# A change to a kernel

A Trainium2 kernel in raw Bass. Each change is traced through the code before it is run; then its result is given, and at the end why.

## The inputs

From the reference program:

~~~python
kernel_name = 'mk_vit_tower_cls_d1_tok_img256_84b0ac'
~~~

The reference program's inputs, by name, type and shape:

~~~text
x: float32 [16, 512, 512, 1]
cls_tok: float32 [1, 1, 256]
L0_tok_pos_emb: float32 [4096, 64]
L0_tok_dense_w: float32 [256, 256]
L0_tok_dense_b: float32 [256]
L0_attn_W_Q: float32 [256, 256]
L0_attn_W_K: float32 [256, 256]
L0_attn_W_V: float32 [256, 256]
L0_ffn_router_w: float32 [8, 256]
L0_ffn_w1: float32 [8, 256, 256]
L0_ffn_b1: float32 [8, 256]
L0_ffn_w2: float32 [8, 256, 256]
L0_ffn_b2: float32 [8, 256]
~~~

## The kernel

This version passes the check below. Parts that the changes do not touch are left out, as marked.

~~~python
from contextlib import ExitStack
import numpy as np
import concourse.bass as bass
from concourse import mybir
F32 = mybir.dt.float32
F32R = mybir.dt.float32r
U32 = mybir.dt.uint32
I32 = mybir.dt.int32
BF16 = mybir.dt.bfloat16
ALU = mybir.AluOpType
ACT = mybir.ActivationFunctionType
AX = mybir.AxisListType
P = 128
IMG, PATCH = 512, 16
B = 16
D = 256
KC = D // P
S = (IMG // PATCH) ** 2
TILES = 4
W = TILES * P
NJ = S // W
NB = B * NJ
E = 8
GAMMA = 0.96875
DECAY = GAMMA ** P
EPS = 1e-5
TOKENS = B * (S + 1)
REC = D + 16
AT_SHARE, AT_ROW = D, D + E
REGION = TOKENS + W
DUMMY = E
NX = (2 * TOKENS + E * (W - 1)) // W
STEPS = 4
NX = -(-NX // STEPS) * STEPS
MIN_X = -(-2 * TOKENS // W)
MOST = -(-TOKENS // W)
SCATTERS = 16 * 2 * TILES
ADDS = 16 * TILES
PADS = 16 * (NX - MIN_X + 1 + E)
def vit_kernel(nc, x_fm, pos_fm, dense_w, dense_b, cls_rows, wq, wk, wv, router_fm, w1, b1_fm, w2, b2,
               rope, mask, ident, iota, before, rows, cls_row, pad_row, starts, steps, numbers, adds_before, out):
    assert NX - MOST > 0
    records = nc.dram_tensor("records", [E * REGION + NX * W, REC], F32, kind="Internal").ap()
    top = ExitStack()
    with top:
        def sem(name):
            return top.enter_context(nc.semaphore(name))
        def wait(eng, s, value):
            if not isinstance(value, int) or value > 0:
                eng.wait_ge(s, value)
        def sb(name, shape, dt=F32):
            return top.enter_context(nc.sbuf_tensor(name, shape, dt))
        pair = [top.enter_context(nc.psum_tensor(f"pair{n}", [P, 2, 512], F32)) for n in range(4)]
# ... lines 54 to 67 left out
def phase1(nc, sem, wait, pair, raw, expert_of, record_of, pad, ident_sb, scattered, cls_scattered, pads_stored,
# ... lines 69 to 72 left out
    with ctx:
        def sb(name, shape, dt=F32):
            return ctx.enter_context(nc.sbuf_tensor(name, shape, dt))
# ... lines 76 to 170 left out
        normed = [sem(f"normed{n}") for n in range(2)]
        at_mm, a_hi_done, a_lo_done = sem("at_mm"), sem("a_hi_done"), sem("a_lo_done")
        q_mm, k_mm, v_mm = sem("q_mm"), sem("k_mm"), sem("v_mm")
        rope_mult, rope_done = sem("rope_mult"), sem("rope_done")
        v_done = sem("v_done")
        s_mm, p_done = sem("s_mm"), sem("p_done")
        kt_mm, kt_done = sem("kt_mm"), sem("kt_done")
        dz_mm, z_done = sem("dz_mm"), sem("z_done")
        o_mm, h1_done = sem("o_mm"), sem("h1_done")
        r_done = sem("r_done")
        nt_mm, nt_done = sem("nt_mm"), sem("nt_done")
        lg_mm, lg_done = sem("lg_mm"), sem("lg_done")
        top_done, idx_done = sem("top_done"), sem("idx_done")
        below_done, expo_done = sem("below_done"), sem("expo_done")
        route = sem("route")
        rank_mm, placed = sem("rank_mm"), sem("placed")
        place_steps = sem("place_steps")
        row_done, begun, pad_done = sem("row_done"), sem("begun"), sem("pad_done")
        table = sem("table")
        raw_loaded = sem("raw_loaded")
        cls_mm, cls_qkv, cls_state = sem("cls_mm"), sem("cls_qkv"), sem("cls_state")
        cls_score, split_hi = sem("cls_score"), sem("split_hi")
        r_stored = [sem(f"r_stored{j}") for j in range(NJ)]
        cls_stored = sem("cls_stored")
        apart = sem("apart")
        EARLY, LATE = 8 * 16, 12 * 16
        ROUTE = 13
        PLACE = 5
        def parity(j, d):
            return (j + d) % NJ
        def image(i, j, d):
            return i + (j + d) // NJ
        def lives(i, j, d):
            return not isinstance(i, int) or 0 <= NJ * i + j + d < NB
        def own(i, j, d=0):
            return NJ * i + j + d + 1
        def both(i, j, d=0):
            return own(i, j, d) + 1
        def states_through(i, j, d=0):
            last = NJ * TILES - 1
            return last * image(i, j, d) + (last if parity(j, d) == NJ - 1 else TILES * (parity(j, d) + 1))
        def state_tiles(j):
            return range(TILES - 1 if j == NJ - 1 else TILES)
        def wait_apart(eng, s, count):
            eng.wait_ge(s, count)
            eng.sem_inc(apart, 1)
        def first_turn(i, j):
            return isinstance(i, int) and i == j == 0
        def schedule(eng, turn):
            for i in range(2):
                for j in range(NJ):
                    turn(i, j)
            with eng.Fori(2, B - 1) as i:
                for j in range(NJ):
                    turn(i, j)
            for i in (B - 1, B):
                for j in range(NJ):
                    turn(i, j)
        block = ctx.enter_context(nc.Block())
        @block.sync
        def _(sp):
            early = ((h0[:, 1, 0, :], cls_rows), (dense_sb, dense_w.rearrange("(k p) n -> p k n", p=P)),
                     (pos_sb, pos_fm), (ident_sb[:, :], ident),
                     (qkv_sb[:, 0, :, :], wq.rearrange("(k p) n -> p k n", p=P)),
                     (qkv_sb[:, 1, :, :], wk.rearrange("(k p) n -> p k n", p=P)),
                     (qkv_sb[:, 2, :, :], wv.rearrange("(k p) n -> p k n", p=P)), (bias_sb[:, :], dense_b))
            late = ((router_sb[:, :, :], router_fm), (rows_sb[:, :, :], rows), (cls_row_sb[:, :], cls_row),
                    (pad_row_sb[:, :], pad_row), (starts_sb[:, :], starts), (iota_sb[:, :], iota),
                    (before_sb[:, :, :], before), (rope_sb[:, :, :, :], rope), (mask_sb[:, :], mask),
                    (steps_sb[:, :], steps), (numbers_sb[:, :], numbers), (adds_before_sb[:, :], adds_before))
            def load_x(i, j):
                wait(sp, x_hi_done, own(i, j, -1))
                wait(sp, x_lo_done, own(i, j, -1))
                sp.dma_start(x_sb[:, :, :], x_fm[bass.ds(NJ * i + j, 1)].rearrange("a p k t -> (a p) k t"))\
                    .then_inc(x_loaded, 16)
            def store_r(i, j):
                sp.wait_ge(r_done, both(i, j))
                sp.dma_start(out[bass.ds(i * (S + 1) + 1 + j * W, W)].rearrange("(c p) n -> p c n", p=P),
                             r_sb[:, j, :, :]).then_inc(r_stored[j], 16)
            for dst, src in early:
                sp.dma_start(dst, src).then_inc(early_loaded, 16)
            load_x(0, 0)
            for dst, src in late:
                sp.dma_start(dst, src).then_inc(loaded, 16)
            load_x(0, 1)
            sp.wait_ge(pad_done, 2)
            for b in range(NX - MIN_X):
                sp.dma_start(records[E * REGION + b * W:E * REGION + (b + 1) * W].rearrange("(p c) n -> p c n", p=P),
                             pad[:, :, :]).then_inc(pads_stored, 16)
            sp.dma_start(out[TOKENS:TOKENS + W].rearrange("(p c) n -> p c n", p=P), pad[:, :, 0:D]).then_inc(pads_stored, 16)
            for e in range(E):
                for m, w in enumerate((w1, w2)):
                    sp.dma_start(raw[:, e, m, :, :], w[e].rearrange("(k p) n -> p k n", p=P)).then_inc(raw_loaded, 16)
            sp.wait_ge(r_done, 1)
            sp.dma_start(out[0:TOKENS].rearrange("(b s) n -> b s n", b=B)[:, 0, :], r_sb[0:B, 1, 0, :])\
                .then_inc(cls_stored, 16)
            def turn(i, j):
                if lives(i, j, 2):
                    load_x(image(i, j, 2), j)
                if lives(i, j, -1):
                    store_r(image(i, j, -1), parity(j, -1))
            schedule(sp, turn)
            sp.wait_ge(table, 2)
            for e in range(E):
                end = nc.values_load(end_of[0:1, e:e + 1], engines=[sp.engine], min_val=e * REGION,
                                     max_val=e * REGION + TOKENS)
                sp.dma_start(records[bass.ds(end, W)].rearrange("(p c) n -> p c n", p=P), pad[:, :, :])\
                    .then_inc(pads_stored, 16)
            sp.wait_ge(cls_stored, 16)
            sp.wait_ge(raw_loaded, 16 * 2 * E)
            for j in range(NJ):
                sp.wait_ge(r_stored[j], 16 * B)
        @block.tensor
        def _(pe):
            def split_product(dst, x, w, x_stationary):
                passes = [(k, a, b) for k in range(KC) for a, b in ((0, 1), (1, 0), (0, 0))]
                for n, (k, a, b) in enumerate(passes):
                    lhs, rhs = (x[a](k), w[b](k)) if x_stationary else (w[b](k), x[a](k))
                    mm = pe.matmul(dst, lhs, rhs, start=(n == 0), stop=(n == len(passes) - 1))
                return mm
            def half_bank(buf, c, width=D):
                return buf[:, c // 2, (c % 2) * D:(c % 2) * D + width]
            def transpose_tiles(src, dst, ready, base, tiles, done):
                for k in range(KC):
                    for c in range(tiles):
                        if k == 0:
                            pe.wait_ge(ready, base + c + 1)
                        mm = pe.transpose(dst[:, k, c * P:(c + 1) * P], src[:, c, k * P:(k + 1) * P], ident_sb[:, :])
                    mm.then_inc(done, 1)
            def project(i, j):
                pe.wait_ge(x_hi_done, own(i, j))
                pe.wait_ge(x_lo_done, own(i, j))
                wait(pe, rope_mult, 2 * own(i, j, -1))
                for c in range(TILES):
                    x = [lambda k, half=half: half[:, k, c * P:(c + 1) * P] for half in (x_hi, x_lo)]
                    w = [lambda k, half=half: half[:, k, :] for half in (dense_hi, dense_lo)]
                    mm = split_product(half_bank(pair[0], c), x, w, True)
                    if c % 2:
                        mm.then_inc(h0_mm, 1)
            def transpose_a(i, j):
                wait(pe, h1_done, 2 * both(i, j, -2))
                transpose_tiles(a_sb, pair[3], normed[0], TILES * own(i, j, -1) + 1, TILES, at_mm)
            def qkv(i, j):
                pe.wait_ge(a_hi_done, 2 * both(i, j))
                pe.wait_ge(a_lo_done, 2 * both(i, j))
                x = (lambda k: a_hi[:, k, :]), (lambda k: a_lo[:, k, :])
                for m, dst, done in ((1, pair[1], k_mm), (0, pair[0], q_mm)):
                    if m == 1:
                        wait(pe, z_done, states_through(i, j, -2) + 2 if lives(i, j, -1) else 0)
                    else:
                        pe.wait_ge(lg_done, both(i, j, -2) if lives(i, j, -2) else 1)
                        pe.wait_ge(h0_done, 2 * own(i, j))
                    for f in range(KC):
                        w = [lambda k, half=half: half[:, m, k, f * P:(f + 1) * P] for half in (qkv_hi, qkv_lo)]
                        split_product(dst[:, f, :], x, w, False).then_inc(done, 1)
                wait(pe, z_done, states_through(i, j, -1))
                for c in range(TILES):
                    x = [lambda k, half=half: half[:, k, c * P:(c + 1) * P] for half in (a_hi, a_lo)]
                    w = [lambda k, half=half: half[:, 2, k, :] for half in (qkv_hi, qkv_lo)]
                    mm = split_product(half_bank(pair[2], c), x, w, True)
                    if c % 2:
                        mm.then_inc(v_mm, 1)
            def scores(i, j):
                pe.wait_ge(rope_done, 2 * own(i, j))
                for c in range(TILES):
                    for k in range(KC):
                        mm = pe.matmul(pair[1][:, 0, c * P:(c + 1) * P], k_sb[:, k, c * P:(c + 1) * P],
                                       q_sb[:, j, k, c * P:(c + 1) * P], start=(k == 0), stop=(k == KC - 1))
                mm.then_inc(s_mm, 1)
                pe.wait_ge(v_done, 2 * own(i, j))
                for c in range(TILES):
                    for k in range(KC):
                        mm = pe.transpose(pair[2][:, c // 2, (c % 2) * D + k * P:(c % 2) * D + (k + 1) * P],
                                          k_sb[:, k, c * P:(c + 1) * P], ident_sb[:, :])
                    if c % 2:
                        mm.then_inc(kt_mm, 1)
            def state_steps(i, j):
                pe.wait_ge(p_done, own(i, j))
                pe.wait_ge(placed, both(i, j, -2))
                for c in state_tiles(j):
                    if c % 2 == 0:
                        pe.wait_ge(kt_done, 2 * own(i, j, -1) + 1 + c // 2)
                    for k in range(KC):
                        mm = pe.matmul(pair[1 + c // 2][:, c % 2, k * D:(k + 1) * D],
                                       kt_sb[:, c, k * P:(k + 1) * P], v_sb[:, j, c, :], start=True, stop=True)
                    mm.then_inc(dz_mm, 1)
            def retention(i, j):
                pe.wait_ge(p_done, own(i, j))
                for c in range(TILES):
                    if c > 0 or j > 0:
                        pe.wait_ge(z_done, states_through(i, j, -1) + c)
                    for k in range(KC):
                        pe.matmul(half_bank(pair[3], c), q_sb[:, j, k, c * P:(c + 1) * P],
                                  z_sb[:, j * TILES + c, k, :], start=(k == 0), stop=False)
                    mm = pe.matmul(half_bank(pair[3], c), p_sb[:, c, :], v_sb[:, j, c, :], start=False, stop=True)
                    if c % 2:
                        mm.then_inc(o_mm, 1)
            def transpose_n(i, j):
                if lives(i, j, 2):
                    pe.wait_ge(h0_done, 2 * own(i, j, 2))
                else:
                    pe.wait_ge(rope_mult, 2 * NB)
                    pe.wait_ge(nt_done, 2 * both(i, j, -1))
                transpose_tiles(rec[:, j, :, :], pair[0], normed[1], TILES * own(i, j, -1) + 1, TILES, nt_mm)
            def logits(src, tiles):
                for c in range(tiles):
                    for k in range(KC):
                        mm = pe.matmul(pair[0][:, 0, c * E:(c + 1) * E], src[:, k, c * P:(c + 1) * P],
                                       router_sb[:, k, :], start=(k == 0), stop=(k == KC - 1))
                mm.then_inc(lg_mm, 1)
            def ranks(parts):
                dst = pair[1][:, 1, 0:(TILES + 1) * E]
                pe.matmul(dst[:, 0:TILES * E], before_bf[0:parts, 0, :],
                          taken[0:parts, :, :].rearrange("p c e -> p (c e)"), start=True, stop=False)
                for c in range(TILES - 1):
                    later = TILES - 1 - c
                    pe.matmul(dst[:, (c + 1) * E:TILES * E].rearrange("p (c e) -> p c e", e=E),
                              before_bf[0:parts, 1, :], taken[0:parts, c:c + 1, :].to_broadcast([parts, later, E]),
                              start=False, stop=(c == TILES - 2))
                for c in range(TILES):
                    mm = pe.matmul(dst[:, TILES * E:], before_bf[0:parts, 1, :], taken[0:parts, c, :],
                                   start=(c == 0), stop=(c == TILES - 1))
                mm.then_inc(rank_mm, 1)
# ... lines 394 to 406 left out
            pe.wait_ge(a_hi_done, 2)
            pe.wait_ge(a_lo_done, 2)
            pe.wait_ge(posw_done, 1)
            for m in range(3):
                x = [lambda k, half=half: half[:, k, 0:P] for half in (a_hi, a_lo)]
                w = [lambda k, half=half: half[:, m, k, :] for half in (qkv_hi, qkv_lo)]
                mm = split_product(half_bank(pair[2], m), x, w, True)
            mm.then_inc(cls_mm, 1)
            pe.wait_ge(cls_qkv, 3)
# ... lines 416 to 426 left out
            def turn(i, j):
# ... lines 428 to 431 left out
                if lives(i, j, 1):
                    project(image(i, j, 1), parity(j, 1))
                if first_turn(i, j):
                    pe.wait_ge(route, ROUTE)
                    pe.wait_ge(rope_mult, 1)
                    ranks(B)
                if lives(i, j, -2):
                    pe.wait_ge(route, ROUTE * both(i, j, -2))
                    pe.wait_ge(placed, both(i, j, -3))
                    if lives(i, j, 0):
                        pe.wait_ge(rope_mult, 2 * own(i, j) - 1)
                    else:
                        pe.wait_ge(z_done, (NJ * TILES - 1) * B)
                    ranks(P)
                if lives(i, j, 0):
# ... lines 447 to 453 left out
                if lives(i, j, -1):
                    pe.wait_ge(nt_done, 2 * both(i, j, -1))
                    logits(nt_sb[:, parity(j, -1), :, :], TILES)
            schedule(pe, turn)
        @block.scalar
        def _(act):
            def copy_banks(dst, src, need, count, done):
                for m in range(2):
                    act.wait_ge(need, count + m + 1)
                    act.activation(dst(m), src[:, m, :], ACT.Copy).then_inc(done, 1)
            def high_x(i, j):
                act.wait_ge(x_loaded, 16 * own(i, j))
                wait(act, h0_mm, 2 * own(i, j, -1))
                wait(act, x_lo_done, own(i, j, -1))
                act.activation(x_hi[:, :, :], x_sb[:, :, :], ACT.Copy).then_inc(x_hi_done, 1)
            def split_a(i, j):
                wait(act, v_mm, 2 * own(i, j, -1))
                copy_banks(lambda m: a_hi[:, m, :], pair[3], at_mm, 2 * both(i, j, -1), a_hi_done)
            def copy_v(i, j):
                wait(act, o_mm, 2 * own(i, j, -2))
                copy_banks(lambda m: v_sb[:, j, 2 * m:2 * m + 2, :].rearrange("p c n -> p (c n)"), pair[2], v_mm,
                           2 * own(i, j, -1), v_done)
            def copy_kt(i, j):
                wait(act, dz_mm, states_through(i, j, -1))
                copy_banks(lambda m: kt_sb[:, 2 * m:2 * m + 2, :].rearrange("p c n -> p (c n)"), pair[2], kt_mm,
                           2 * own(i, j, -1), kt_done)
            def copy_n(i, j):
                wait(act, lg_mm, both(i, j, -2))
                copy_banks(lambda m: nt_sb[:, j, m, :], pair[0], nt_mm, 2 * both(i, j, -1), nt_done)
            def exps(tiles, turn_no):
                act.wait_ge(below_done, turn_no + 1)
                act.activation(expo[:, 0:tiles, :], below[:, 0:tiles, :], ACT.Exp).then_inc(expo_done, 1)
# ... lines 486 to 503 left out
            def turn(i, j):
                if lives(i, j, 0):
                    copy_v(i, j)
                if first_turn(i, j):
                    exps(1, 0)
                if lives(i, j, -2):
                    exps(TILES, both(i, j, -3))
                if lives(i, j, 0):
                    copy_kt(i, j)
# ... lines 513 to 520 left out
        def _(dve):
            def take_moments(which, src, tiles, turn_no):
                for c in range(tiles):
                    ins = dve.bn_stats(stats[which][:, c, :], src[:, c, :])
                ins.then_inc(stats_done[which], 1)
                wait_apart(dve, stats_done[which], turn_no + 1)
                for c in range(tiles):
                    ins = dve.bn_aggr(moments[which][:, c, :], stats[which][:, c, :])
                ins.then_inc(moments_done[which], 1)
            def norm(which, src, dst, tiles, turn_no, free):
                free()
                dve.wait_ge(moments_done[which], turn_no + 1)
                dve.wait_ge(rstd_done[which], turn_no + 1)
                for c in range(tiles):
                    dve.tensor_scalar(dst[:, c, :], src[:, c, :], moments[which][:, c, 0:1], rstd[which][:, c:c + 1],
                                      ALU.subtract, ALU.mult).then_inc(normed[which], 1)
            def two_tiles(buf, m):
                return buf[:, 2 * m:2 * m + 2, :].rearrange("p c n -> p (c n)")
            def add_position(i, j):
                wait(dve, h1_done, 2 * both(i, j, -2))
                for m in range(2):
                    dve.wait_ge(h0_mm, 2 * own(i, j, -1) + m + 1)
                    dve.tensor_tensor(two_tiles(h0[:, j, :, :], m), pair[0][:, m, :],
                                      two_tiles(posw, 2 * j + m), ALU.add).then_inc(h0_done, 1)
            def first_moments(i, j):
                dve.wait_ge(h0_done, 2 * own(i, j))
                take_moments(0, h0[:, j, :, :], TILES, both(i, j, -1))
            def first_norm(i, j):
                norm(0, h0[:, j, :, :], a_sb, TILES, both(i, j, -1), lambda: dve.wait_ge(at_mm, 2 * both(i, j, -1)))
            def low_a(i, j):
                wait(dve, v_mm, 2 * own(i, j, -1))
                for m in range(2):
                    dve.wait_ge(a_hi_done, 2 * both(i, j, -1) + m + 1)
                    dve.tensor_tensor(a_lo[:, m, :], pair[3][:, m, :], a_hi[:, m, :].bitcast(F32), ALU.subtract)\
                        .then_inc(a_lo_done, 1)
            def rotate(i, j, m):
                src, mm, tables = ((pair[1], k_mm, 2), (pair[0], q_mm, 0))[m]
                wait(dve, rope_done, 2 * own(i, j, -1) - 1 + m)
                dve.wait_ge(mm, 2 * own(i, j))
                for dst, table in ((by_cos, tables), (by_sin, tables + 1)):
                    ins = dve.tensor_tensor(dst[:, m, :, :], src[:, :, :],
                                            rope_sb[:, table, j:j + 1, :].to_broadcast([P, 2, W]), ALU.mult)
                ins.then_inc(rope_mult, 1)
            def masked(i, j):
                dve.wait_ge(s_mm, own(i, j))
                wait(dve, o_mm, 2 * own(i, j, -1))
                dve.tensor_tensor(p_sb[:, :, :], pair[1][:, 0, :].rearrange("p (c n) -> p c n", c=TILES),
                                  mask_sb[:, :].unsqueeze(1).to_broadcast([P, TILES, P]), ALU.mult)\
                    .then_inc(p_done, 1)
            def states(i, j, tiles):
                for c in tiles:
                    dve.wait_ge(dz_mm, states_through(i, j, -1) + c + 1)
                    n = j * TILES + c
                    if n > 0:
                        dve.wait_ge(z_done, states_through(i, j, -1) + c)
                    dve.scalar_tensor_tensor(z_sb[:, n + 1, :, :].rearrange("p k n -> p (k n)"),
                                             z_sb[:, n, :, :].rearrange("p k n -> p (k n)"), DECAY,
                                             pair[1 + c // 2][:, c % 2, :], ALU.mult, ALU.add).then_inc(z_done, 1)
            def after_retention(i, j):
                dve.wait_ge(r_done, both(i, j, -1))
                for m in range(2):
                    dve.wait_ge(o_mm, 2 * own(i, j, -1) + m + 1)
                    dve.tensor_tensor(two_tiles(h1, m), pair[3][:, m, :], two_tiles(h0[:, j, :, :], m), ALU.add)\
                        .then_inc(h1_done, 1)
                dve.wait_ge(h1_done, 2 * both(i, j))
                take_moments(1, h1, TILES, both(i, j, -1))
            def second_norm(i, j):
                def free_records():
                    wait(dve, scattered[j], SCATTERS * i)
                    if isinstance(i, int) and i == j == 0:
                        dve.wait_ge(cls_scattered, 32)
                    wait(dve, nt_mm, 2 * both(i, j, -2))
                norm(1, h1, rec[:, j, :, 0:D], TILES, both(i, j, -1), free_records)
            def take_logits(tiles, turn_no):
                dve.wait_ge(lg_mm, turn_no + 1)
                dve.tensor_copy(lg[:, 0:tiles, :], pair[0][:, 0, 0:tiles * E].rearrange("p (c e) -> p c e", e=E))\
                    .then_inc(lg_done, 1)
            def router(tiles, turn_no, j):
                T = slice(0, tiles)
                shape = [P, tiles, E]
                landed = [ROUTE * turn_no]
                def step(ins):
                    ins.then_inc(route, 1)
                    landed[0] = landed[0] + 1
                def steps_landed():
                    dve.wait_ge(route, landed[0])
                wait_apart(dve, lg_done, turn_no + 1)
                for c in range(tiles):
                    ins = dve.max(top8[:, c, :], lg[:, c, :])
                ins.then_inc(top_done, 1)
                dve.wait_ge(top_done, turn_no + 1)
                dve.tensor_tensor(below[:, T, :], lg[:, T, :], top8[:, T, 0:1].to_broadcast(shape), ALU.subtract)\
                    .then_inc(below_done, 1)
                for c in range(tiles):
                    ins = dve.max_index(idx8[:, c, :], top8[:, c, :], lg[:, c, :])
                ins.then_inc(idx_done, 1)
                dve.wait_ge(idx_done, turn_no + 1)
# ... lines 618 to 622 left out
                dve.wait_ge(expo_done, turn_no + 1)
                step(dve.tensor_reduce(zsum[:, T], expo[:, T, :], AX.X, ALU.add))
                steps_landed()
                step(dve.reciprocal(zrec[:, T], zsum[:, T]))
                step(dve.tensor_tensor(hits[:, T, :], hit0[:, T, :], hit1[:, T, :], ALU.add))
                steps_landed()
                wait(dve, rank_mm, turn_no)
                step(dve.tensor_copy(taken[:, T, :], hits[:, T, :]))
                step(dve.tensor_tensor(prob[:, T, :], expo[:, T, :], zrec[:, T].unsqueeze(2).to_broadcast(shape),
                                       ALU.mult))
                steps_landed()
                step(dve.tensor_tensor(picked[:, T, :], prob[:, T, :], hits[:, T, :], ALU.mult))
                steps_landed()
                step(dve.tensor_reduce(psum2[:, T], picked[:, T, :], AX.X, ALU.add))
                steps_landed()
                step(dve.tensor_scalar(psum2[:, T], psum2[:, T], 1e-12, None, ALU.max))
                steps_landed()
                step(dve.reciprocal(prec2[:, T], psum2[:, T]))
                steps_landed()
                step(dve.tensor_tensor(rec[:, j, T, AT_SHARE:AT_SHARE + E], picked[:, T, :],
                                       prec2[:, T].unsqueeze(2).to_broadcast(shape), ALU.mult))
            def places(turn_no, j, buffer_free):
                ranked = pair[1][:, 1, 0:(TILES + 1) * E].rearrange("p (c e) -> p c e", e=E)
                base = PLACE * turn_no
                dve.wait_ge(rank_mm, turn_no + 1)
                dve.tensor_tensor(place[:, :, :], ranked[:, 0:TILES, :],
                                  free[:, :].unsqueeze(1).to_broadcast([P, TILES, E]), ALU.add)\
                    .then_inc(place_steps, 1)
                dve.wait_ge(place_steps, base + 1)
                dve.tensor_tensor(free[:, :], ranked[:, TILES, :], free[:, :], ALU.add).then_inc(placed, 1)
                for n, hit in enumerate((hit0, hit1)):
                    dve.tensor_tensor(mine[:, n, :, :], place[:, :, :], hit[:, :, :], ALU.mult)\
                        .then_inc(place_steps, 1)
                dve.wait_ge(place_steps, base + 3)
                dve.tensor_reduce(minef[:, :, :], mine[:, :, :, :], AX.X, ALU.add).then_inc(place_steps, 1)
                buffer_free()
                dve.wait_ge(place_steps, base + 4)
                dve.tensor_copy(place_of[:, j, :, :], minef[:, :, :]).then_inc(place_steps, 1)
            def output_rows(i, j):
                dve.wait_ge(place_steps, PLACE * both(i, j, -1))
                dve.tensor_copy(rec[:, j, :, AT_ROW:AT_ROW + 1].bitcast(U32), rows_sb[:, j, :].unsqueeze(2))\
                    .then_inc(row_done, 1)
                dve.wait_ge(row_done, 2 * own(i, j, -1) + 1)
                dve.tensor_scalar(rows_sb[:, j, :], rows_sb[:, j, :], float(S + 1), None, ALU.add).then_inc(row_done, 1)
            dve.memset(half[:, :], -0.5).then_inc(half_set, 1)
            dve.memset(taken[:, :, :], 0.0).then_inc(begun, 1)
# ... lines 669 to 674 left out
            take_moments(0, h0[:, 1, :, :], 1, 0)
            norm(0, h0[:, 1, :, :], a_sb, 1, 0, lambda: None)
            dve.wait_ge(dense_split, 1)
            dve.tensor_tensor(dense_lo[:, :, :], dense_sb, dense_hi[:, :, :].bitcast(F32), ALU.subtract)\
                .then_inc(dense_split, 1)
            def add_bias(part):
                dve.wait_ge(posw_mm, part + 1)
                for c in range(TILES):
                    ins = dve.tensor_tensor(posw[:, part * TILES + c, :],
                                            pair[1 + part][:, c // 2, (c % 2) * D:(c % 2) * D + D], bias_sb[:, :],
                                            ALU.add)
                return ins
            add_bias(0)
            for m in range(2):
                dve.wait_ge(a_hi_done, m + 1)
                dve.tensor_tensor(a_lo[:, m, 0:P], pair[3][:, m, 0:P], a_hi[:, m, 0:P].bitcast(F32), ALU.subtract)\
                    .then_inc(a_lo_done, 1)
            add_bias(1).then_inc(posw_done, 1)
            dve.wait_ge(posw_done, 1)
# ... lines 694 to 704 left out
            dve.wait_ge(cls_qkv, 3)
            dve.tensor_tensor(qk0, q0, k0, ALU.mult).then_inc(cls_score, 1)
            dve.wait_ge(cls_score, 1)
            dve.tensor_reduce(s0[:, :], qk0, AX.X, ALU.add).then_inc(cls_score, 1)
            dve.wait_ge(cls_score, 2)
            dve.scalar_tensor_tensor(h1[:, 0, :], v0, s0[:, 0:1], h0[:, 1, 0, :], ALU.mult, ALU.add)\
                .then_inc(h1_done, 2)
            dve.wait_ge(h1_done, 2)
            take_moments(1, h1, 1, 0)
            norm(1, h1, rec[:, 1, :, 0:D], 1, 0, lambda: None)
            low_a(0, 0)
            take_logits(1, 0)
            def turn(i, j):
                if lives(i, j, -2):
                    take_logits(TILES, both(i, j, -3))
                if lives(i, j, 0):
                    rotate(i, j, 0)
                    rotate(i, j, 1)
                if first_turn(i, j):
                    router(1, 0, 1)
                    places(0, 1, lambda: None)
                if lives(i, j, -2):
                    router(TILES, both(i, j, -3), j)
                if lives(i, j, -1):
                    after_retention(image(i, j, -1), parity(j, -1))
                if lives(i, j, -2):
                    def buffer_free():
                        wait(dve, scattered[j], SCATTERS * image(i, j, -2))
                    places(both(i, j, -3), j, buffer_free)
                    output_rows(image(i, j, -2), j)
                if lives(i, j, 1):
# ... lines 736 to 752 left out
            def step(ins):
                ins.then_inc(table, 1)
                made[0] += 1
            def steps_landed():
                dve.wait_ge(table, made[0])
            def by_expert(buf, n):
                return buf[:, :].unsqueeze(1).to_broadcast([P, n, E])
            dve.wait_ge(placed, NB + 1)
            dve.wait_ge(rope_done, 2 * NB)
            step(dve.tensor_tensor(count[:, :], free[:, :], starts_sb[:, :], ALU.subtract))
# ... lines 763 to 766 left out
            steps_landed()
            step(dve.tensor_reduce(blocks_of[:, :], fuller[:, :, :], AX.X, ALU.add))
            steps_landed()
            step(dve.tensor_tensor_scan(blocks_to[:, :], ones[:, :], blocks_of[:, :], 0.0, ALU.mult, ALU.add))
            steps_landed()
            step(dve.tensor_tensor(past[:, :, :], numbers_sb[:, :].unsqueeze(2).to_broadcast([P, NX, E]),
                                   by_expert(blocks_to, NX), ALU.is_ge))
            steps_landed()
            step(dve.tensor_reduce(expert_f[:, :], past[:, :, :], AX.X, ALU.add))
            step(dve.tensor_tensor(past_blocks[:, :, :], past[:, :, :], by_expert(blocks_of, NX), ALU.mult))
            steps_landed()
            step(dve.tensor_reduce(skipped[:, :], past_blocks[:, :, :], AX.X, ALU.add))
            steps_landed()
            step(dve.tensor_tensor(skipped[:, :], numbers_sb[:, :], skipped[:, :], ALU.subtract))
            steps_landed()
            step(dve.tensor_scalar(skipped[:, :], skipped[:, :], float(W), None, ALU.mult))
            steps_landed()
            step(dve.scalar_tensor_tensor(record_f[:, :], expert_f[:, :], float(REGION), skipped[:, :], ALU.mult,
                                          ALU.add))
            step(dve.tensor_scalar(real_expert[:, :], expert_f[:, :], float(E - 1), None, ALU.min))
            step(dve.tensor_tensor(stays[:, 1:], expert_f[:, 1:], expert_f[:, :NX - 1], ALU.is_equal))
            step(dve.tensor_scalar(has_round[:, :], adds_before_sb[:, :], float(ADDS), None, ALU.is_gt))
            steps_landed()
            step(dve.tensor_tensor(past[:, :, 0], real_expert[:, :], expert_f[:, :], ALU.is_equal))
            step(dve.tensor_tensor(stays[:, 1:], stays[:, 1:], has_round[:, 1:], ALU.mult))
            steps_landed()
            step(dve.tensor_tensor(stays[:, 1:], stays[:, 1:], past[:, 1:, 0], ALU.mult))
            steps_landed()
            step(dve.scalar_tensor_tensor(stays[:, 1:], stays[:, 1:], -float(ADDS), adds_before_sb[:, 1:], ALU.mult,
                                          ALU.add))
            steps_landed()
            step(dve.tensor_copy(adds_due[:, 1:], stays[:, 1:]))
# ... lines 799 to 802 left out
        def _(pool):
            def inverse_deviation(which, tiles, turn_no):
                wait_apart(pool, moments_done[which], turn_no + 1)
                pool.tensor_scalar(var_eps[which][:, 0:tiles], moments[which][:, 0:tiles, 1], EPS, None, ALU.add)\
                    .then_inc(var_done[which], 1)
                pool.wait_ge(var_done[which], turn_no + 1)
                pool.tensor_tensor(rstd[which][:, 0:tiles], var_eps[which][:, 0:tiles], half[:, 0:tiles], ALU.pow)\
                    .then_inc(rstd_done[which], 1)
            def low_x(i, j):
                pool.wait_ge(x_hi_done, own(i, j))
                wait(pool, h0_mm, 2 * own(i, j, -1))
                pool.tensor_tensor(x_lo[:, :, :], x_sb[:, :, :], x_hi[:, :, :].bitcast(F32), ALU.subtract)\
                    .then_inc(x_lo_done, 1)
            def rotate(i, j, m):
                if m == 1:
                    wait(pool, o_mm, 2 * own(i, j, -2))
                    dst = q_sb[:, j, :, :]
                else:
                    wait(pool, kt_mm, 2 * own(i, j, -1))
                    dst = k_sb[:, :, :]
                pool.wait_ge(rope_mult, 2 * own(i, j, -1) + m + 1)
                pool.tensor_tensor(dst[:, 0, :], by_cos[:, m, 0, :], by_sin[:, m, 1, :], ALU.subtract)
                pool.tensor_tensor(dst[:, 1, :], by_cos[:, m, 1, :], by_sin[:, m, 0, :], ALU.add)\
                    .then_inc(rope_done, 1)
            def residual(i, j):
                wait(pool, r_stored[j], 16 * i)
                if isinstance(i, int) and i == j == 0:
                    pool.wait_ge(cls_stored, 16)
                pool.wait_ge(normed[1], TILES * own(i, j) + 1)
                pool.tensor_tensor(r_sb[:, j, :, :], h1[:, :, :], rec[:, j, :, 0:D], ALU.add).then_inc(r_done, 1)
            def scatter(i, j, tiles):
                wait_apart(pool, row_done, 2 * own(i, j, -1) + 1)
                for c in tiles:
                    for n in range(2):
                        pool.indirect_dma_start(records, bass.IndirectOffsetOnAxis(ap=place_of[:, j, n, c:c + 1], axis=0),
                                                rec[:, j, c, :], None).then_inc(scattered[j], 16)
            pool.wait_ge(half_set, 1)
            inverse_deviation(0, 1, 0)
# ... lines 841 to 843 left out
            pool.tensor_scalar(qkv_hi[:, :, :, :].rearrange(whole), qkv_sb[:, :, :, :].rearrange(whole), 1.0, 0.0,
                               ALU.mult, ALU.add).then_inc(split_hi, 1)
            pool.wait_ge(split_hi, 1)
            pool.tensor_tensor(qkv_lo[:, :, :, :].rearrange(whole), qkv_sb[:, :, :, :].rearrange(whole),
# ... lines 848 to 850 left out
            pool.wait_ge(normed[1], 1)
            pool.tensor_tensor(r_sb[:, 1, 0, :], h1[:, 0, :], rec[:, 1, 0, 0:D], ALU.add).then_inc(r_done, 1)
            low_x(0, 1)
            def turn(i, j):
                if lives(i, j, 0):
                    rotate(i, j, 0)
                    rotate(i, j, 1)
                if first_turn(i, j):
                    pool.wait_ge(place_steps, PLACE)
                    for n in range(2):
                        pool.indirect_dma_start(records, bass.IndirectOffsetOnAxis(ap=place_of[0:B, 1, n, 0:1], axis=0),
                                                rec[0:B, 1, 0, :], None).then_inc(cls_scattered, 16)
                if lives(i, j, -3):
                    scatter(image(i, j, -3), parity(j, -3), range(TILES // 2, TILES))
                if lives(i, j, -1):
                    inverse_deviation(1, TILES, both(i, j, -2))
                if lives(i, j, 1):
                    inverse_deviation(0, TILES, both(i, j, 0))
                if lives(i, j, -1):
                    residual(image(i, j, -1), parity(j, -1))
# ... lines 871 to 876 left out
def phase2(nc, sem, wait, pair, raw, expert_of, record_of, adds_due, ident_sb, arrivals, records, b1_fm,
           b2, out):
    ctx = ExitStack()
    with ctx:
        def sb(name, shape, dt=F32):
            return ctx.enter_context(nc.sbuf_tensor(name, shape, dt))
        SIDE = 2 * KC * D
# ... lines 884 to 908 left out
        POOLS = 5
        def w_lo(eng, n):
            e, m = n // 2, n % 2
            half = m * SIDE + KC * D
            eng.wait_ge(w_hi_done, n + 1)
            return eng.tensor_tensor(every[:, e, half:half + KC * D], raw[:, e, m, :, :].rearrange("p k n -> p (k n)"),
                                     every[:, e, m * SIDE:half].bitcast(F32), ALU.subtract)
        def own(i, j, d=0):
            return STEPS * i + j + d + 1
        def lives(i, j, d):
            return not isinstance(i, int) or 0 <= STEPS * i + j + d < NX
        def at(i, j, d):
            return i + (j + d) // STEPS, (j + d) % STEPS
        def schedule(eng, turn):
            for j in range(STEPS):
                turn(0, j)
            with eng.Fori(1, NX // STEPS - 1) as i:
                for j in range(STEPS):
                    turn(i, j)
            for j in range(STEPS):
                turn(NX // STEPS - 1, j)
        block = ctx.enter_context(nc.Block())
        @block.sync
        def _(sp):
            def load(i, j):
                wait(sp, t_mm, 2 * own(i, j, -STEPS))
                wait(sp, share_here, own(i, j, -STEPS))
                first = nc.values_load(record_of[0:1, bass.ds(STEPS * i + j, 1)], engines=[sp.engine], min_val=0,
                                       max_val=E * REGION + (NX - 1) * W)
                sp.dma_start(x_in[:, j, :, :], records[bass.ds(first, W)].rearrange("(p c) n -> p c n", p=P))\
                    .then_inc(x_loaded[j], 16)
            for dst, src in ((b2_sb[:, :, :], b2), (b1_sb[:, :, :], b1_fm)):
                sp.dma_start(dst, src).then_inc(small_in, 16)
            for s, count in arrivals:
                sp.wait_ge(s, count)
            for j in range(STEPS):
                load(0, j)
            def turn(i, j):
                if lives(i, j, STEPS):
                    load(*at(i, j, STEPS))
            schedule(sp, turn)
            for j in range(STEPS):
                sp.wait_ge(added[j], ADDS * (NX // STEPS))
        @block.tensor
        def _(pe):
            def transposes(i, j):
                pe.wait_ge(x_loaded[j], 16 * (i + 1))
                wait(pe, x_hi_done, 2 * own(i, j, -1))
                wait(pe, x_lo_done, 2 * own(i, j, -1))
                for k in range(KC):
                    for c in range(TILES):
                        mm = pe.transpose(pair[0][:, k, c * P:(c + 1) * P], x_in[:, j, c, k * P:(k + 1) * P],
                                          ident_sb[:, :])
                    mm.then_inc(t_mm, 1)
            def first(i, j):
                o = j % 2
                pe.wait_ge(x_hi_done, 2 * own(i, j))
                pe.wait_ge(x_lo_done, 2 * own(i, j))
                pe.wait_ge(w1_here, own(i, j))
                wait(pe, gelu_done, 2 * own(i, j, -2))
                w = w1_sb[:, o, :].rearrange("p (h k n) -> p h k n", h=2, k=KC)
                for f in range(KC):
                    n = 0
                    for k in range(KC):
                        for h, x in ((1, x_hi), (0, x_lo), (0, x_hi)):
                            mm = pe.matmul(pair[1 + 2 * o][:, f, :], w[:, h, k, f * P:(f + 1) * P], x[:, k, :],
                                           start=(n == 0), stop=(n == 3 * KC - 1))
                            n += 1
                    mm.then_inc(h_mm, 1)
            def second(i, j):
                o = j % 2
                e = nc.values_load(expert_of[0:1, bass.ds(STEPS * i + j, 1)], engines=[pe.engine], min_val=0,
                                   max_val=E - 1)
                pe.wait_ge(g_lo_done, own(i, j))
                wait(pe, y_full_done, own(i, j, -1))
                for c in range(TILES):
                    dst = pair[2][:, c // 2, (c % 2) * D:(c % 2) * D + D]
                    n = 0
                    for k in range(KC):
                        for x, h in ((g_hi, 1), (g_lo, 0), (g_hi, 0)):
                            part = SIDE + (h * KC + k) * D
                            w = every[:, bass.ds(e, 1), part:part + D].rearrange("p a n -> p (a n)")
                            mm = pe.matmul(dst, x[:, o, k, c * P:(c + 1) * P], w, start=(n == 0), stop=(n == 3 * KC - 1))
                            n += 1
                mm.then_inc(y_mm, 1)
            transposes(0, 0)
            pe.wait_ge(w_lo_done, 2 * E - POOLS)
            pe.wait_ge(w_lo_pool, POOLS)
            first(0, 0)
            transposes(0, 1)
            def turn(i, j):
                if lives(i, j, 1):
                    first(*at(i, j, 1))
                if lives(i, j, 2):
                    transposes(*at(i, j, 2))
                second(i, j)
            schedule(pe, turn)
        @block.scalar
        def _(act):
            def high_x(i, j):
                for k in range(KC):
                    wait(act, h_mm, 2 * own(i, j, -1))
                    act.wait_ge(t_mm, 2 * own(i, j, -1) + k + 1)
                    act.activation(x_hi[:, k, :], pair[0][:, k, :], ACT.Copy).then_inc(x_hi_done, 1)
            def gelu(i, j):
                o = j % 2
                wait(act, g_lo_done, own(i, j, -2))
                act.wait_ge(w1_here, own(i, j))
                for f in range(KC):
                    act.wait_ge(h_mm, 2 * own(i, j, -1) + f + 1)
                    act.activation(g[:, o, f, :], pair[1 + 2 * o][:, f, :], ACT.Gelu, bias=bias[:, o, f:f + 1])\
                        .then_inc(gelu_done, 1)
            def high_g(i, j):
                o = j % 2
                wait(act, y_mm, own(i, j, -2))
                act.wait_ge(gelu_done, 2 * own(i, j))
                act.activation(g_hi[:, o, :, :], g[:, o, :, :], ACT.Copy).then_inc(g_hi_done, 1)
            def weigh(i, j):
                act.wait_ge(share_here, own(i, j))
                act.wait_ge(y_full_done, own(i, j))
                ii, jj = at(i, j, -2)
                wait(act, added[jj], ADDS * (ii + 1))
                for c in range(TILES):
                    ins = act.activation(y_sb[:, j % 2, c, :], y_full[:, c, :], ACT.Copy, scale=share[:, j, c:c + 1])
                ins.then_inc(y_done, 1)
            for e in range(E):
                for m in range(2):
                    act.activation(every[:, e, m * SIDE:m * SIDE + KC * D],
                                   raw[:, e, m, :, :].rearrange("p k n -> p (k n)"), ACT.Copy).then_inc(w_hi_done, 1)
            high_x(0, 0)
            gelu(0, 0)
            high_x(0, 1)
            high_g(0, 0)
            def turn(i, j):
                if lives(i, j, 1):
                    gelu(*at(i, j, 1))
                if lives(i, j, 2):
                    high_x(*at(i, j, 2))
                if lives(i, j, -1):
                    weigh(*at(i, j, -1))
                if lives(i, j, 1):
                    high_g(*at(i, j, 1))
            schedule(act, turn)
            weigh(NX // STEPS - 1, STEPS - 1)
        @block.vector
        def _(dve):
            def expert(i, j):
                return nc.values_load(expert_of[0:1, bass.ds(STEPS * i + j, 1)], engines=[dve.engine], min_val=0,
                                      max_val=E - 1)
            def low_x(i, j):
                for k in range(KC):
                    dve.wait_ge(x_hi_done, 2 * own(i, j, -1) + k + 1)
                    dve.tensor_tensor(x_lo[:, k, :], pair[0][:, k, :], x_hi[:, k, :].bitcast(F32), ALU.subtract)\
                        .then_inc(x_lo_done, 1)
            def take_w1(i, j):
                e = expert(i, j)
                wait(dve, gelu_done, 2 * own(i, j, -2))
                dve.sem_inc(apart, 1)
                dve.tensor_copy(w1_sb[:, j % 2, :], every[:, bass.ds(e, 1), 0:SIDE].rearrange("p a n -> p (a n)"))
                dve.tensor_copy(bias[:, j % 2, :], b1_sb[:, bass.ds(e, 1), :].rearrange("p a n -> p (a n)"))\
                    .then_inc(w1_here, 1)
            def take_share(i, j):
                e = expert(i, j)
                wait(dve, y_done, own(i, j, -STEPS))
                wait(dve, added[j], ADDS * i)
                dve.sem_inc(apart, 1)
                dve.tensor_copy(out_bias[:, j, :], b2_sb[:, bass.ds(e, 1), :].rearrange("p a n -> p (a n)"))
                dve.tensor_copy(share[:, j, :].unsqueeze(2), x_in[:, j, :, bass.ds(AT_SHARE + e, 1)])
                dve.tensor_copy(row_of[:, j, :].unsqueeze(2), x_in[:, j, :, AT_ROW:AT_ROW + 1].bitcast(U32))\
                    .then_inc(share_here, 1)
            def low_g(i, j):
                o = j % 2
                dve.wait_ge(g_hi_done, own(i, j))
                dve.tensor_tensor(g_lo[:, o, :, :], g[:, o, :, :], g_hi[:, o, :, :].bitcast(F32), ALU.subtract)\
                    .then_inc(g_lo_done, 1)
            def add_b2(i, j):
                dve.wait_ge(share_here, own(i, j))
                dve.wait_ge(y_mm, own(i, j))
                wait(dve, y_done, own(i, j, -1))
                dve.tensor_tensor(y_full[:, :, :], pair[2][:, :, :].rearrange("p b (c n) -> p (b c) n", n=D),
                                  out_bias[:, j:j + 1, :].to_broadcast([P, TILES, D]), ALU.add)\
                    .then_inc(y_full_done, 1)
            for n in range(POOLS, 2 * E):
                w_lo(dve, n).then_inc(w_lo_done, 1)
            low_x(0, 0)
            dve.wait_ge(small_in, 16 * 2)
            dve.wait_ge(w_lo_done, 2 * E - POOLS)
            dve.wait_ge(w_lo_pool, POOLS)
            take_w1(0, 0)
            take_share(0, 0)
            take_w1(0, 1)
            low_x(0, 1)
            def turn(i, j):
                if lives(i, j, -1):
                    add_b2(*at(i, j, -1))
                low_g(i, j)
                if lives(i, j, 2):
                    take_w1(*at(i, j, 2))
                    low_x(*at(i, j, 2))
                if lives(i, j, 1):
                    take_share(*at(i, j, 1))
            schedule(dve, turn)
            add_b2(NX // STEPS - 1, STEPS - 1)
        @block.gpsimd
        def _(pool):
            for n in range(POOLS):
                w_lo(pool, n).then_inc(w_lo_pool, 1)
            def turn(i, j):
                pool.wait_ge(y_done, own(i, j))
                if lives(i, j, -1):
                    due = nc.values_load(adds_due[0:1, bass.ds(STEPS * i + j, 1)], engines=[pool.engine], min_val=1,
                                         max_val=ADDS * (NX // STEPS))
                    pool.wait_ge(added[(j - 1) % STEPS], due)
                pool.sem_inc(apart, 1)
                for c in range(TILES):
                    pool.indirect_dma_start(
                        out, bass.IndirectOffsetOnAxis(ap=row_of[:, j, c:c + 1], axis=0),
                        y_sb[:, j % 2, c, :], None, compute_op=ALU.add).then_inc(added[j], 16)
            schedule(pool, turn)
_INS = ("x_fm", "pos_fm", "dense_w", "dense_b", "cls_rows", "wq", "wk", "wv", "router_fm", "w1", "b1_fm", "w2",
        "b2", "rope", "mask", "ident", "iota", "before", "rows", "cls_row", "pad_row", "starts", "steps", "numbers",
        "adds_before")
def _patches(img):
    n, g = img.shape[0], IMG // PATCH
    return img.reshape(n, g, PATCH, g, PATCH).transpose(0, 2, 4, 1, 3).reshape(n, D, S)
# ... lines 1134 to 1157 left out
def kernel(**inputs):
# ... lines 1159 to 1185 left out
    for name in _INS:
        v = _np.ascontiguousarray(given[name])
        arrays[name] = v
        args[name] = nc.dram_tensor(name, v.shape, _mybir.dt.from_np(v.dtype), kind="ExternalInput").ap()
    out = nc.dram_tensor("out", (TOKENS + W, D), _mybir.dt.float32, kind="ExternalOutput").ap()
# ... lines 1191 to 1194 left out
~~~

## The check

Each version is built for the chip and then run in the instruction-level simulator with its race detector on. The run must end, and the outputs must be finite and agree with the reference within bounds. A version can fail by a data race, a semaphore race, a deadlock, NaN or inf, wrong values, a read of memory that it has not written, or a refusal by the build. The simulator fills memory that was never written with NaN and refuses most reads of bytes that still belong to an earlier tile.

## Change 1, to the kernel above

~~~diff
--- before.py
+++ after.py
@@ -209,6 +209,8 @@
         def states_through(i, j, d=0):
             last = NJ * TILES - 1
             return last * image(i, j, d) + (last if parity(j, d) == NJ - 1 else TILES * (parity(j, d) + 1))
+        def step_bank(c):
+            return pair[1][:, 1 - c, :] if c < 2 else pair[2][:, c - 2, :]
         def state_tiles(j):
             return range(TILES - 1 if j == NJ - 1 else TILES)
         def wait_apart(eng, s, count):
@@ -282,9 +284,11 @@
                 sp.wait_ge(r_stored[j], 16 * B)
         @block.tensor
         def _(pe):
-            def split_product(dst, x, w, x_stationary):
-                passes = [(k, a, b) for k in range(KC) for a, b in ((0, 1), (1, 0), (0, 0))]
+            def split_product(dst, x, w, x_stationary, low_ready=None):
+                passes = [(k, 0, b) for k in range(KC) for b in (1, 0)] + [(k, 1, 0) for k in range(KC)]
                 for n, (k, a, b) in enumerate(passes):
+                    if a == 1 and k == 0 and low_ready:
+                        low_ready()
                     lhs, rhs = (x[a](k), w[b](k)) if x_stationary else (w[b](k), x[a](k))
                     mm = pe.matmul(dst, lhs, rhs, start=(n == 0), stop=(n == len(passes) - 1))
                 return mm
@@ -312,7 +316,6 @@
                 transpose_tiles(a_sb, pair[3], normed[0], TILES * own(i, j, -1) + 1, TILES, at_mm)
             def qkv(i, j):
                 pe.wait_ge(a_hi_done, 2 * both(i, j))
-                pe.wait_ge(a_lo_done, 2 * both(i, j))
                 x = (lambda k: a_hi[:, k, :]), (lambda k: a_lo[:, k, :])
                 for m, dst, done in ((1, pair[1], k_mm), (0, pair[0], q_mm)):
                     if m == 1:
@@ -322,7 +325,8 @@
                         pe.wait_ge(h0_done, 2 * own(i, j))
                     for f in range(KC):
                         w = [lambda k, half=half: half[:, m, k, f * P:(f + 1) * P] for half in (qkv_hi, qkv_lo)]
-                        split_product(dst[:, f, :], x, w, False).then_inc(done, 1)
+                        low_ready = (lambda: pe.wait_ge(a_lo_done, 2 * both(i, j))) if m == 1 and f == 0 else None
+                        split_product(dst[:, f, :], x, w, False, low_ready).then_inc(done, 1)
                 wait(pe, z_done, states_through(i, j, -1))
                 for c in range(TILES):
                     x = [lambda k, half=half: half[:, k, c * P:(c + 1) * P] for half in (a_hi, a_lo)]
@@ -345,13 +349,15 @@
                     if c % 2:
                         mm.then_inc(kt_mm, 1)
             def state_steps(i, j):
-                pe.wait_ge(p_done, own(i, j))
-                pe.wait_ge(placed, both(i, j, -2))
                 for c in state_tiles(j):
+                    if c == 0:
+                        pe.wait_ge(placed, 1 if first_turn(i, j) else both(i, j, -2))
+                    elif c == 1:
+                        pe.wait_ge(p_done, own(i, j))
                     if c % 2 == 0:
                         pe.wait_ge(kt_done, 2 * own(i, j, -1) + 1 + c // 2)
                     for k in range(KC):
-                        mm = pe.matmul(pair[1 + c // 2][:, c % 2, k * D:(k + 1) * D],
+                        mm = pe.matmul(step_bank(c)[:, k * D:(k + 1) * D],
                                        kt_sb[:, c, k * P:(k + 1) * P], v_sb[:, j, c, :], start=True, stop=True)
                     mm.then_inc(dz_mm, 1)
             def retention(i, j):
@@ -575,7 +581,7 @@
                         dve.wait_ge(z_done, states_through(i, j, -1) + c)
                     dve.scalar_tensor_tensor(z_sb[:, n + 1, :, :].rearrange("p k n -> p (k n)"),
                                              z_sb[:, n, :, :].rearrange("p k n -> p (k n)"), DECAY,
-                                             pair[1 + c // 2][:, c % 2, :], ALU.mult, ALU.add).then_inc(z_done, 1)
+                                             step_bank(c), ALU.mult, ALU.add).then_inc(z_done, 1)
             def after_retention(i, j):
                 dve.wait_ge(r_done, both(i, j, -1))
                 for m in range(2):
~~~

### Trace

1. Hunks in order.
- `step_bank(c)` is new: c=0 is `pair[1][:, 1, :]`, c=1 is `pair[1][:, 0, :]`, and c=2, 3 are `pair[2]` banks 0 and 1.
- `split_product` reorders its passes and gains an optional `low_ready` callback.
- `qkv` loses its leading `a_lo_done` wait.
- `qkv` passes that wait as `low_ready` for m=1, f=0.
- `state_steps` waits `placed` at c=0 and `p_done` at c=1, and writes `step_bank(c)`.
- `states` on the Vector engine reads `step_bank(c)`.

2. Sizes. S is 32*32 = 1024, W is 512, NJ is 2, NB is 32, KC is 2. One `pair` plane is 512 fp32, one 2 KiB bank. `step_bank(c)` is [P, 512], and `[:, k*D:(k+1)*D]` gives columns 0:256 and 256:512, as before. Writer and reader use the same function, so tile c is read where it was written. The second k group's start clears the bits of a bank whose first group is already complete. By the Trainium skill's PSUM page only bits are cleared, so that data stays.

3. Does `split_product` still sum the same terms? The old list per k is hi*lo, lo*hi, hi*hi. The new list is (0,0,1), (0,0,0), (1,0,1), (1,0,0), (0,1,0), (1,1,0) as (k,a,b). These are the same six products, with start at n=0 and stop at n=5. Only fp32 rounding order moves. `project` gives no callback and has already waited `x_lo_done`. The v products come later in the PE stream than the callback.

4. Is `a_lo` read before it is written? The first a=1 pass is n=4, and `if a == 1 and k == 0 and low_ready:` runs just before that matmul for m=1, f=0. It waits `a_lo_done` at 2*both(i,j): 4 at turn (0,0), 6 at (0,1). Both halves k=0 and 1 are covered at once. The later f, m and v products follow on the same queue. The lambda is called during that iteration, so i and j are right. No operand is reached early.

5. Did the early `a_lo_done` wait protect anything else? `low_a` reads `pair[3]`, while the four earlier matmuls write `pair[1]` bank 0. The next writers of `pair[3]`, retention and the next `transpose_a`, need `qkv`'s wait to have passed, and the callback is inside `qkv`. The accumulation group stays open across the wait, but nothing else on PE runs between, and no other group shares that bank. That move closes.

6. `pair[1]` reuse by k. For a turn with a predecessor, `wait(pe, z_done, states_through(i, j, -2) + 2 ...)` covers tiles c=0 and c=1 of the previous turn. Those are both banks of `pair[1]`, now in swapped order but both included. At (0,0) the wait is zero; an earlier reader of `pair[1]` is `add_bias(0)`. The posw increment comes after `add_bias(1)` on the Vector queue, and PE has waited `posw_done` in its prologue. The second `add_bias` increments on its last instruction, and that queue is strict FIFO by the Trainium skill. The k write is guarded against that read.

7. Tile c=0 into `pair[1]` bank 1 without `p_done`. Who used bank 1 before? First, k with f=1, read by the Vector `rotate(i, j, 0)`. `scores` waits `rope_done` 2*own, which Pool raises after `rope_mult`, so those reads are over. Second, `ranks` writes `dst = pair[1][:, 1, ...]` and `places` reads it twice. The first read is complete at `dve.wait_ge(place_steps, base + 1)`, and the second carries `.then_inc(placed, 1)`. One `placed` count therefore covers both reads. `masked` reads bank 0, a different bank, which is no collision.

8. Is the `placed` value right?
- (0,0): both(0,0,-2) is 0, which would not cover `ranks(B)`, whose reader is `places(0, ...)`. The special case waits 1.
- (0,1): both is 1; no `ranks` occurs since index -1 does not live.
- (1,0): both is 2; `ranks(P)` for image 0 is read by places with turn_no 1, making `placed` 2.
- Loop trip i=2, j=0: both is 4; the class turn plus turns 0, 1 and 2 have been placed, total 4.
- (15,1), the last live turn: both is 31, and the class turn plus turns 0 to 29 make 31.
For symbolic i, `first_turn` is false and the expression stays. The counts match.

9. Tile c=1 into bank 0. Its previous contents are the scores, read by `masked`, which increments `p_done`. `elif c == 1: pe.wait_ge(p_done, own(i, j))` stands before the write. Odd j runs tiles 0, 1, 2, so c=1 always exists. Bank 0 closes.

10. Other operands of c=0. `kt_sb[:, 0]` needs the first `kt_done` increment, still waited at c=0. That copy fills tiles 0 and 1, so c=1 is also covered. `v_sb` is ordered by `v_done` in `scores`. Placement of the PE calls sits partly in `turn`, partly left out; the diff alters no call order. c=2 and c=3 keep `pair[2]` and their second `kt_done` wait, after both copies have read it.

11. Deadlock? Each PE wait is moved later or implied by the old one. The new `placed` ≥ 1 at (0,0) needs `places(0, 1, ...)`, printed ahead of the left-out remainder of the Vector `turn`. `masked` is not among the printed calls before it, so the old `p_done` wait there already implied `placed`. `places` needs only `rank_mm`, from `ranks(B)` on PE, which is printed before the left-out part. The Vector engine needed `masked` ahead of `states` already. There is no new cycle.

12. Semaphores. `placed` and `p_done` have Vector as sole incrementer, in queue order, and `dz_mm` still counts one per tile in tile order. `copy_kt` waits all previous dz counts, so `kt_sb` is not overwritten early. `copy_v` follows the preceding turn's `copy_kt` on ScalarE, which covers the older `v_sb` readers. No threshold can be met by another increment.

13. `ranks` over the swapped bank. In a live turn, bank 1 was refilled by k after z_done, and `rope_mult` at 2*own-1 covers its reading. In the tail, `z_done` at 7*16 = 112 covers every state. This agrees with 4+3 tiles per image.

14. Weighing: the riskiest access is tile 0's write into the bank that `ranks` uses, especially at (0,0). It is closed by `pe.wait_ge(placed, 1 if first_turn(i, j) else both(i, j, -2))`. No fault remains in the printed lines; the forecast is a pass, with residual doubt about the left-out turn order.

Verdict before the run: it passes the check (chance of passing: 90 in 100).

### Result

The version passed the check.

## Why change 1 passed

A near version failed with a data race:

~~~text
PsumBankConflict: PSUM bank conflict (core 0): PE WRITE(pair1) and the earlier DVE READ(pair1) both use PSUM bank 3, partitions 0-31, and nothing orders them: the earlier instruction is DVE instruction #70 and engine PE is only synchronized with DVE instructions through #68.
Prior Instruction I-2294 : DVE TensorTensor wait:S[place_steps]>=1 out=[dt.float32@free_set:[[8, 128], [1, 8]]] in=[dt.float32@pair1_set+544:[[1024, 128], [1, 8]], dt.float32@free_set:[[8, 128], [1, 8]]] op=AluOpType.add  update:S[placed]++1
[cut]
~~~

From that version to this one:

~~~diff
--- before.py
+++ after.py
@@ -352,5 +352,5 @@
                 for c in state_tiles(j):
                     if c == 0:
-                        pe.wait_ge(placed, both(i, j, -2))
+                        pe.wait_ge(placed, 1 if first_turn(i, j) else both(i, j, -2))
                     elif c == 1:
                         pe.wait_ge(p_done, own(i, j))
~~~

The riskiest spot is tile 0 of `state_steps` in the first turn. `step_bank(0)` is `pair[1][:, 1, :]`, the bank that `ranks` fills and `places` reads, and the c=0 write no longer waits for `p_done`. `both(0,0,-2)` is 0, so `placed` would hold nothing back there, although `ranks(B)` has run for the class rows. The line `pe.wait_ge(placed, 1 if first_turn(i, j) else both(i, j, -2))` asks for 1.

The near version had the bare `both(i, j, -2)`. Its message names I-2294, the Vector add reading pair1 at element 544 and incrementing `placed`. 544 is 512 + 32, column `TILES * E` of bank 1, which is `ranked[:, TILES, :]` in `places`. PE was synchronized with the Vector engine only through #68, and this read is #70. The PE instruction is cut from the message; it is likely the c=0 matmul at (0,0).

One count suffices: the other read of `ranked` is finished at `dve.wait_ge(place_steps, base + 1)`. Later turns need no special case: at (0,1) the value is 1, at (1,0) it is 2.

The rule, from the message and the PSUM page, is that two engines' accesses to one bank and quadrant must be ordered, whatever the columns. Bank 0 keeps its `p_done` wait at c=1, and `a_lo` its wait before the first low pass.

On a chip. No chip run of this version is shown, and a pass in the simulator leaves that open.

The trace in hindsight. The forecast was right. Steps 7 and 8 decided it: they found the bank shared with `places` and that `both(0,0,-2)` is 0. The thresholds 0, 1, 2, 4 and 31 recount correctly.

Step 11 is false in "`places` needs only `rank_mm`". `places` also waits `place_steps` at base+1, base+3 and base+4, and `router(1, 0, 1)` ahead of it on the queue waits `expo_done` from ScalarE. The Vector engine raises those `place_steps` counts itself, and `exps(1, 0)` raises `expo_done`.

Step 11's claim that the old `p_done` wait implied `placed` rests on the left-out call of `masked`, and steps 5 and 10 lean on left-out turn order. The pass settles the doubt about that order for this simulated check.

To carry over. When tiles swap PSUM banks and a wait is narrowed, list every earlier reader of the new bank and evaluate the replacement threshold in the first turn; here a formula giving 0 left the class rows' reads unguarded.
